# A change to a kernel

A Trainium2 kernel in raw Bass. Each change is traced through the code before it is run; then its result is given, and at the end why.

## The inputs

From the reference program:

~~~python
kernel_name = 'mk_adaln_d2_jaxref_r8_1eb60a'
~~~

The reference program's inputs, by name, type and shape:

~~~text
L0_attn_x: float32 [1, 2048, 128]
L0_attn_Wq: float32 [128, 128]
L0_attn_Wk: float32 [128, 128]
L0_attn_Wv: float32 [128, 128]
L0_attn_Wo: float32 [128, 128]
L0_attn_Wbet: float32 [128, 16]
L0_attn_Wf: float32 [128, 16]
L0_attn_norm_w: float32 [128]
L0_ffn_qw: float32 [128, 128]
L0_ffn_qb: float32 [128]
L0_ffn_kw: float32 [128, 32]
L0_ffn_kb: float32 [32]
L0_ffn_vw: float32 [128, 32]
L0_ffn_vb: float32 [32]
L0_ffn_ow: float32 [128, 128]
L0_ffn_ob: float32 [128]
L0_ffn_gate_w: float32 [128, 8]
L0_ffn_w1: float32 [8, 128, 256]
L0_ffn_w2: float32 [8, 256, 128]
L0_ffn_norm1_w: float32 [128]
L0_ffn_norm2_w: float32 [128]
L0_c: float32 [1, 128]
L0_wmod: float32 [128, 768]
L1_attn_Wq: float32 [8, 128, 128]
L1_attn_bq: float32 [8, 128]
L1_attn_Wk: float32 [8, 128, 128]
L1_attn_bk: float32 [8, 128]
L1_attn_Wv: float32 [8, 128, 128]
L1_attn_bv: float32 [8, 128]
L1_attn_Wo: float32 [8, 128, 128]
L1_attn_bo: float32 [8, 128]
L1_attn_ln1_s: float32 [8, 128]
L1_attn_ln1_b: float32 [8, 128]
L1_attn_Wf1: float32 [8, 128, 512]
L1_attn_bf1: float32 [8, 512]
L1_attn_Wf2: float32 [8, 512, 128]
L1_attn_bf2: float32 [8, 128]
L1_attn_ln2_s: float32 [8, 128]
L1_attn_ln2_b: float32 [8, 128]
L1_ffn_gate_w: float32 [8, 128]
L1_ffn_w1: float32 [8, 128, 352]
L1_ffn_w2: float32 [8, 352, 128]
L1_ffn_w3: float32 [8, 128, 352]
L1_c: float32 [1, 128]
L1_wmod: float32 [128, 768]
~~~

## The kernel

This version passes the check below. Parts that the changes do not touch are left out, as marked.

~~~python
import math
import struct
from contextlib import ExitStack
import concourse.bass as bass
from concourse import mybir
F32 = mybir.dt.float32
BF16 = mybir.dt.bfloat16
I32 = mybir.dt.int32
ALU = mybir.AluOpType
ACT = mybir.ActivationFunctionType
AX = mybir.AxisListType
P = 128
T = 2048
D = 128
NT = T // P
CH = 512
NC = T // CH
TPC = CH // P
# ... lines 19 to 22 left out
NB, FB = 8, 512
# ... lines 24 to 34 left out
def build(nc, A, out):
    ctx = ExitStack()
    with ctx:
# ... lines 38 to 41 left out
        PS = ctx.enter_context(nc.psum_tensor("PS", [P, 8, CH], F32))
# ... lines 43 to 46 left out
        HT = sb("HT", [P, T])
        ident = sb("ident", [P, P])
# ... lines 49 to 59 left out
        lnz1 = sb("lnz1", [P, 1])
# ... lines 61 to 70 left out
        def norm_set(tag, **kw):
            s = {n: sem(f"s_{n}{tag}") for n in ("stat", "rstd", "normed", "normg", "turned", "feat", "tok") if n not in kw}
# ... lines 73 to 82 left out
        def cs(c):
            return slice(CH * c, CH * c + CH)
        def norm_stats(v, chain, S_, src, c, eps, rms):
            for t in tiles(c):
                last = v.bn_stats(st[:, t, :], src[:, t, :])
# ... lines 88 to 97 left out
        def norm_rstd(g, chain, S_, k, c, rms):
# ... lines 99 to 102 left out
            g.tensor_tensor(nb[:, a], nm1[:, a], rs[:, a], ALU.mult).then_inc(S_["rstd"], 1)
        def norm_pow(g, S_, k, c):
            g.wait_ge(S_["stat"], upto(k, c))
            g.tensor_tensor(rs[:, ts_(c)], vh[:, ts_(c)], mhalf[:, ts_(c)], ALU.pow).then_inc(S_["rstd"], 1)
        def v_norm_apply(v, S_, src, k, c):
            v.wait_ge(S_["rstd"], upto(k, c))
            for t in tiles(c):
                last = v.tensor_scalar(XN[:, t, :], src[:, t, :], ag[:, t, 0:1], rs[:, t:t + 1], ALU.subtract, ALU.mult)
            last.then_inc(S_["normed"], 1)
        def norm_apply(a, S_, src, k, c):
            a.wait_ge(S_["rstd"], upto(k, c))
            for t in tiles(c):
                last = a.activation(XN[:, t, :], src[:, t, :], ACT.Identity, scale=rs[:, t:t + 1],
                                    bias=nb[:, t:t + 1])
            last.then_inc(S_["normed"], 1)
        def norm_turn(pe, S_, k, c, free=None):
# ... lines 119 to 122 left out
            for j, t in enumerate(tiles(c)):
                last = pe.transpose(PS[:, 7, P * j:P * j + P], XN[:, t, :], ident[:, :])
            last.then_inc(S_["turned"], 1)
        def norm_feat(a, S_, k, c, scale, bias):
            a.wait_ge(S_["turned"], upto(k, c))
            return a.activation(HT[:, cs(c)], PS[:, 7, :], ACT.Identity, scale=scale, bias=bias).then_inc(S_["feat"], 1)
        def norm_tok(v, chain, S_, k, c, scale, bias):
            v.wait_ge(S_["normg"], upto(k, c))
            a = ts_(c)
            m = v.tensor_tensor(H[:, a, :], XN[:, a, :], scale.unsqueeze(1).to_broadcast([P, TPC, D]), ALU.mult)
            if bias is not None:
                chain.link(m)
                m = v.tensor_tensor(H[:, a, :], H[:, a, :], bias.unsqueeze(1).to_broadcast([P, TPC, D]), ALU.add)
# ... lines 136 to 216 left out
        def g_pre(g, chain):
            chain.link(g.memset(ident[:, :], 0.0))
# ... lines 219 to 221 left out
            g.memset(lnz1[:, :], -0.5 * math.log(1e-6))
            g.memset(mhalf[:, :], -0.5)
            chain.link(g.memset(eps1[:, :], 1e-6))
            g.affine_select(out=ident[:, :], in_=ident[:, :], compare_op=ALU.not_equal, fill=1.0,
# ... lines 226 to 241 left out
        def pe_turn_x(pe, c):
# ... lines 243 to 246 left out
            for j, t in enumerate(tiles(c)):
                last = pe.transpose(PS[:, 6 + c % 2, P * j:P * j + P], XN[:, t, :], ident[:, :])
            last.then_inc(SM["turned"], 1)
        def pe_qkv(pe, c):
            pe.wait_ge(s_w0, 7 * 16)
            pe.wait_ge(SM["feat"], c + 1)
            for s in tiles(c):
# ... lines 254 to 256 left out
                pe.matmul(PS[:, s % 4, 0:NQ + D], HT[:, P * s:P * s + P], WC[:, :], start=True, stop=True).then_inc(s_amm, 1)
# ... lines 258 to 269 left out
        def act_feat_x(a, c):
            a.wait_ge(SM["turned"], c + 1)
            a.wait_ge(s_modv, 1)
            a.activation(HT[:, cs(c)], PS[:, 6 + c % 2, :], ACT.Identity, scale=modc[:, 0, 1:2], bias=modc[:, 0, 0:1]).then_inc(SM["feat"], 1)
# ... lines 274 to 408 left out
        def act_state(a):
            for s in range(NT):
                for x in range(2):
                    a.wait_ge(s_state, hx(s, x))
                    for h in range(HH * x, HH * x + HH):
                        n = 2 * D + H0 + h
                        last = a.activation(AS[:, :, h, :], SS[s % 2][:, :, h, :], ACT.Copy, scale=SG[:, s, n:n + 1])
# ... lines 416 to 433 left out
        def pe_w(pe, s, x):
            pe.wait_ge(s_pr, hx(s, x))
            for i in range(HD):
                pe.matmul(PS[:, x, 0:HH * SCOL], ident[:, :], PR[:, i, heads(x), :].rearrange("p h c -> p (h c)"), start=i == 0, stop=False,
                          skip_group_check=True)
            pe.matmul(PS[:, x, 0:HH * SCOL].rearrange("p (h c) -> p h c", h=HH)[:, :, 0:HD], ident[:, :],
                      V0[:, s, HH * HD * x:HH * HD * (x + 1)].rearrange("p (h c) -> p h c", h=HH),
                      start=False, stop=True, skip_group_check=True).then_inc(s_w, 1)
        def pe_o(pe, s, x):
# ... lines 443 to 445 left out
            for i in range(HD):
                last = pe.matmul(PS[:, 2 + s % 2, HH * SCOL * x:HH * SCOL * (x + 1)], ident[:, :],
# ... lines 448 to 458 left out
        def pe_spread(pe, k):
# ... lines 460 to 464 left out
            for n in range(4):
# ... lines 466 to 472 left out
                last = pe.transpose(PS[:, 4 + k % 4, P * n:P * n + P], m, ident[:, :])
            last.then_inc(s_rt, 1)
        def pe_chain(pe):
# ... lines 476 to 484 left out
            for j in range(HD):
                last = pe.transpose(PS[:, j // 4, P * (j % 4):P * (j % 4) + P], SH[:, :, j], ident[:, :])
# ... lines 487 to 495 left out
        def act_spread(a, k):
            a.wait_ge(s_rt, k + 1)
            a.wait_ge(s_qs, hx(NT - 2, 1))
            a.activation(big[:, CH * k:CH * k + CH], PS[:, 4 + k % 4, :], ACT.Copy).then_inc(s_ra, 1)
# ... lines 500 to 512 left out
        def v_chain(v, chain):
# ... lines 514 to 516 left out
            for k in range(0, NR, 2):
# ... lines 518 to 522 left out
                v.tensor_copy(big[:, CH * k:CH * k + CH], PS[:, 4 + k % 4, :]).then_inc(s_rv, 1)
# ... lines 524 to 536 left out
        def pe_corr(pe, s):
# ... lines 538 to 540 left out
            pe.matmul(o, ident[:, :], O[:, s, :, 0:HD], start=True, stop=False, skip_group_check=True)
            pe.wait_ge(s_cp, s + 1)
            for j in range(n):
                last = pe.matmul(o, ident[:, :], CP[s % 3][:, j, :, :].rearrange("p h c -> p (h c)"), start=False, stop=j == n - 1,
                                 skip_group_check=True)
            last.then_inc(s_cs, 1)
        def pe_turn_o(pe, c):
# ... lines 548 to 550 left out
            for j, t in enumerate(tiles(c)):
                last = pe.transpose(PS[:, c % 2, P * j:P * j + P], Y[:, t, :], ident[:, :])
            last.then_inc(s_ot, 1)
        def pe_proj_o(pe, c):
# ... lines 555 to 557 left out
            for j, t in enumerate(tiles(c)):
                last = pe.matmul(PS[:, 2 + c % 2, P * j:P * j + P], HT[:, P * t:P * t + P], Wo0[:, :], start=True, stop=True)
# ... lines 560 to 577 left out
        def act_ht(a, c):
            a.wait_ge(s_ot, c + 1)
            a.activation(HT[:, cs(c)], PS[:, c % 2, :], ACT.Copy).then_inc(s_otc, 1)
# ... lines 581 to 659 left out
        KP = tmpb[:, 3 * T:3 * T + 3 * CH].rearrange("p (a n) -> p a n", a=3)
        PB = tmpb[:, 0:4 * T].bitcast(F32).rearrange("p (b j n) -> p b j n", b=2, j=REP)
        AO = tmpb[:, 4 * T:6 * T].bitcast(F32).rearrange("p (s d) -> p s d", s=NT)
        PV = sb("PV", [P, CH], F32, b0)
# ... lines 664 to 748 left out
        def g_sel(g, chain):
            g.memset(SELQ[:, :, :, :], 0.0)
            chain.link(g.memset(SELK[:, :, :], 0.0))
            for c in range(NC):
                last = g.tensor_copy(kf[32 * c:32 * c + 32, :], ident[32 * c:32 * c + 32, 32 * c:32 * c + HD])
            chain.link(last)
            for n, (a, b) in enumerate(TERMS):
                g.tensor_copy(SELQ[:, a, :, :].rearrange("r j (x n i) -> r j x n i", x=2, n=HD)[:, :, :, n, :],
                              ident[0:32, 0:32].rearrange("r (j x i) -> r j x i", j=2, x=2))
# ... lines 758 to 761 left out
        def v_kones(v, chain):
            v.wait_ge(s_const, 1)
            k2 = kones[:, 1:3]
            chain.link(v.tensor_reduce(k2, ident[:, :].rearrange("p (x q) -> p x q", x=2)[:, :, SK:SK + HD], AX.X, ALU.add))
            chain.link(v.tensor_reduce(kones[:, 0:1], k2, AX.X, ALU.add))
            v.sem_inc(s_kone, 1)
        def g_gqa_pre(g, chain):
            chain.link(g.memset(VS[:, :, :, :], 0.0))
            g.tensor_copy(identb[:, :], ident[:, :]).then_inc(s_const2, 1)
# ... lines 771 to 783 left out
        def pe_turn_q(pe, c):
# ... lines 785 to 788 left out
            for j, t in enumerate(tiles(c)):
                last = pe.transpose(PS[:, 7 - 2 * (c % 2), P * j:P * j + P], XN[:, t, :], ident[:, :])
            last.then_inc(SM["turned"], 1)
        def pe_proj_k(pe, c):
            pe.matmul(PS[32 * c:32 * c + 32, 4, :], gw["kw"][:, :], HT[:, cs(c)], start=True, stop=True,
                      tile_position=(0, 32 * c)).then_inc(s_b0k, 1)
        def pe_proj_q(pe, c):
            if c >= 2:
                pe.wait_ge(s_q32, c - 1)
            pe.matmul(PS[:, c % 2, :], gw["qw"][:, :], HT[:, cs(c)], start=True, stop=True).then_inc(s_b0q, 1)
        def pe_proj_v(pe, c):
            for t in tiles(c):
                last = pe.matmul(PS[:, 6, 32 * t:32 * t + 32], HT[:, P * t:P * t + P], gw["vw"][:, :], start=True, stop=True)
# ... lines 802 to 823 left out
        def act_stack(a, n):
            what, c, jj = STK[n]
            a.wait_ge(s_stk, n + 1)
            if what == "q":
                a.activation(QST[:, jj, cs(c)], PS[:, 2 + n % 2, :], ACT.Identity, bias=zero1[:, 0:1]).then_inc(s_stkc, 1)
            else:
                a.activation(KST[:, 0, cs(c)], PS[:, 2 + n % 2, :], ACT.Identity, bias=kones[:, 0:1]).then_inc(s_stkc, 1)
# ... lines 831 to 852 left out
        def act_q32(a, c):
            a.wait_ge(s_b0q, c + 1)
            a.activation(yq[:, cs(c)], PS[:, c % 2, :], ACT.Identity, bias=gw["qb"][:, 0:1]).then_inc(s_q32, 1)
        def act_gqa_pre(a):
# ... lines 857 to 859 left out
            for c in range(NC):
                a.wait_ge(SM["turned"], upto(1, c))
                a.activation(HT[:, cs(c)], PS[:, 7 - 2 * (c % 2), :], ACT.Identity, scale=modc[:, 0, 4:5],
                             bias=modc[:, 0, 3:4]).then_inc(SM["feat"], 1)
# ... lines 864 to 868 left out
            a.activation(PV[:, :], PS[:, 4, :], ACT.Identity, bias=gw["kb"][:, 0:1]).then_inc(s_k32, 1)
# ... lines 870 to 893 left out
        def v_split(v, chain, x, q, done, n):
            v.tensor_copy(q(0), x).then_inc(done, 1)
            v.wait_ge(done, n + 1)
            chain.link(v.tensor_tensor(x, x, q(0), ALU.subtract))
            v.tensor_copy(q(1), x).then_inc(done, 1)
            v.wait_ge(done, n + 2)
            v.tensor_tensor(q(2), x, q(1), ALU.subtract).then_inc(done, 1)
# ... lines 901 to 916 left out
        def pe_job(pe, job):
# ... lines 918 to 925 left out
            if what == "max":
# ... lines 927 to 931 left out
                for x in range(2):
                    r = slice(64 * x, 64 * x + SK)
                    pe.matmul(PS[:, b + x, :], QST[r, 2 * g + jj, CH * qc + P * t:CH * qc + P * t + P], KST[r, g, cs(kc)],
# ... lines 935 to 938 left out
            elif what == "turn_ao":
                pe.wait_ge(s_ao, NU - NC + u + 1)
                for j, t in enumerate(tiles(u)):
                    m = pe.transpose(PS[:, b, P * j:P * j + P], AO[:, t, :], ident[:, :])
# ... lines 943 to 948 left out
            elif what == "turn_n":
                pe.wait_ge(SM["normed"], upto(2, u))
                pe.sem_inc(SM["normg"], 1)
                for j, t in enumerate(tiles(u)):
                    m = pe.transpose(PS[:, b, P * j:P * j + P], XN[:, t, :], ident[:, :])
                m.then_inc(s_mjob, 2)
                pe.sem_inc(SM["turned"], 1)
            elif what == "logits":
                pe.wait_ge(R0["s_in"], 16)
                pe.wait_ge(SM["feat"], upto(2, u))
                for j, t in enumerate(tiles(u)):
                    m = pe.matmul(PS[:, b, E0 * j:E0 * j + E0], HT[:, P * t:P * t + P], gate0[:, :], start=True, stop=True)
                m.then_inc(s_mjob, 2)
            else:
                for t in range(TPC):
                    m = pe.transpose(PS[:, b, P * t:P * t + P], PV[:, P * t:P * t + P], ident[:, :])
                m.then_inc(s_mjob, 2)
        def v_job(v, chain, job):
# ... lines 967 to 992 left out
            elif what == "ow":
# ... lines 994 to 1000 left out
                if u != 0:
                    for c in ((0, 1) if u == 1 else (u,)):
                        v.wait_ge(SM["rstd"], upto(2, c))
                        v.tensor_tensor(XN[:, ts_(c), :], Y[:, ts_(c), :], rs[:, ts_(c)].unsqueeze(2).to_broadcast([P, TPC, D]),
                                        ALU.mult).then_inc(SM["normed"], 1)
            elif what == "turn_n":
                v.tensor_scalar(HT[:, cs(u)], PS[:, b, :], gw["n1c"][:, 0:1], None, ALU.mult).then_inc(SM["feat"], 1)
# ... lines 1008 to 1042 left out
        def pe_values(pe, u, kt, half):
# ... lines 1044 to 1047 left out
            h = slice(CH // 2 * half, CH // 2 * (half + 1))
# ... lines 1049 to 1093 left out
        def act_gqa(a):
            for u in range(NU):
                for kt in range(NT):
# ... lines 1097 to 1100 left out
                    for j in range(REP):
                        at = UI * u + REP * kt + j
                        a.wait_ge(s_qk, at + 1)
                        a.activation(PB[:, kt % 2, j, :], PS[:, at % 3, :], ACT.Exp, scale=HD ** -0.5).then_inc(s_exp, 1)
# ... lines 1105 to 1116 left out
        def router(tag, stack, E, nth):
# ... lines 1118 to 1122 left out
            r["scr"] = nc.dram_tensor(f"scr_w{tag}", (NT, E, P), F32).ap()
# ... lines 1124 to 1129 left out
        def v_top2(v, chain, r):
            L, t, m, k = r["L"], r["t"], r["m"], r["k"]
            for n, one in enumerate(("one", "two")):
                src = L
                if n:
                    chain.link(v.tensor_scalar(r["u"][:, :, :], r["one"][:, :, :], -1e30, None, ALU.mult))
                    chain.link(v.tensor_tensor(r["u"][:, :, :], r["u"][:, :, :], L[:, :, :], ALU.add))
                    src = r["u"]
                chain.link(v.tensor_reduce(m[:, :], src[:, :, :], AX.X, ALU.max))
                chain.link(v.tensor_tensor(t[:, :, :], src[:, :, :], bc(m[:, :]), ALU.is_equal))
# ... lines 1140 to 1142 left out
        def pe_weights(pe, r):
            pe.wait_ge(r["s_w"], r["nth"])
            pe.transpose(PS[:, 5, 0:P], r["wt"][:, :, :].rearrange("p s e -> p (s e)"), ident[:, :]).then_inc(r["s_tr"], 1)
# ... lines 1146 to 1161 left out
        HID = sb("HID", [P, 4, CH], F32, c0)
# ... lines 1163 to 1205 left out
        def pe_route0(pe, r):
            pe.wait_ge(r["s_cnt"], 1)
            pe.matmul(PS[:, 6, 0:8], below[:, :], r["two"][:, 0, :], start=True, stop=True).then_inc(r["s_cntd"], 1)
            for _ in range(3):
                pe.matmul(PS[:, 7, :], ident[:, :], HT[:, cs(0)], start=True, stop=True)
# ... lines 1211 to 1217 left out
        def sp_row(sp, r, e, k):
            src = r["scr"].rearrange("s e p -> e s p")
            src = src[e] if isinstance(e, int) else src[bass.ds(e, 1), :, :].rearrange("e s p -> (e s) p")
            sp.dma_start(SB[:, k, :, :], src.partition_broadcast(P)).then_inc(s_sb0[k], 16)
# ... lines 1222 to 1234 left out
        def pe_sums0(pe):
            for c in range(NC):
                pe.matmul(PS[:, c, :], ident[:, :], HT[:, cs(c)], start=True, stop=False, skip_group_check=True)
            pe.sem_inc(s_hfree, 4)
        def pe_row(pe, r):
            pe.wait_ge(r["s_pd"], r["nth"])
            for c in range(NC):
                for j, t in enumerate(tiles(c)):
                    last = pe.matmul(PS[:, 4 + c, P * j:P * j + P], ident[:, E0 * t:E0 * t + 1].to_broadcast([P, P]), r["wtT"][:, :],
# ... lines 1244 to 1258 left out
        def pe_pair0(pe, out_at):
            for i in range(2 * IT + 3):
                if i < 2 * IT:
# ... lines 1262 to 1266 left out
                    pe.matmul(PS[:, 4 + i % 4, :], W1[:, k, P * m:P * m + P], HT[:, cs(c)], start=True, stop=True).then_inc(s_h, 1)
# ... lines 1268 to 1280 left out
        def pe_back0(pe, c):
            pe.wait_ge(s_oc, c + 1)
            for j, t in enumerate(tiles(c)):
                last = pe.transpose(PS[:, BACK0[c], P * j:P * j + P], OT[:, P * t:P * t + P], ident[:, :])
# ... lines 1285 to 1330 left out
            x2(0)
            for c in range(1, NC):
                x2(c)
                v_norm_apply(v, S4, X, 4, c - 1)
            v_norm_apply(v, S4, X, 4, NC - 1)
        def v_moe0(v):
            with v.Fori(0, E0 // 2):
                for i in range(2 * IT):
                    k, c = i // IT, i % IT // M0
                    if i % IT == 0:
                        v.wait_ge(s_sb0[k], 16)
                    v.wait_ge(s_g, i + 1)
                    v.tensor_tensor(HID[:, i % 4, :], HID[:, i % 4, :], SB[:, k, ts_(c), :].rearrange("p t n -> p (t n)"),
                                    ALU.mult).then_inc(s_hid, 1)
                for s in s_sb0:
                    v.sem_inc(s, -16)
                v.sem_inc(s_g, -2 * IT)
        def pe_back(pe, OT):
            for c in range(NC):
                pe.wait_ge(s_oc, NC + c + 1)
                for j, t in enumerate(tiles(c)):
                    last = pe.transpose(PS[:, 4 + c, P * j:P * j + P], OT[:, P * t:P * t + P], ident[:, :])
                last.then_inc(s_ott, 1)
        def act_back(a, OT, hfree, scale):
            a.wait_ge(hfree, 4)
            for c in range(NC):
                a.activation(OT[:, cs(c)], PS[:, c, :], ACT.Identity, scale=scale).then_inc(s_oc, 1)
        c0.close()
        d0 = ExitStack()
        G2B = sb("G2B", [P, CH], F32, d0)
        Y1, Y2 = sb("Y1", [P, CH], F32, d0), sb("Y2", [P, CH], F32, d0)
        N1, N2 = sb("N1", [P, TPC, D], F32, d0), sb("N2", [P, TPC, D], F32, d0)
        BS = sb("BS", [P, 2, TPC, 6], F32, d0)
        BA = sb("BA", [P, 2, TPC, 2], F32, d0)
        VE = sb("VE", [P, 2, TPC], F32, d0)
        RR = sb("RR", [P, 2, TPC], F32, d0)
        X1 = sb("X1", [P, 2, CH], F32, d0)
        HF = sb("HF", [P, KF, CH], F32, d0)
        EK, RK = sb("EK", [P, NC, CH], F32, d0), sb("RK", [P, NC, CH], F32, d0)
        Q1 = sb("Q1", [P, T], F32, d0)
        ZR = sb("ZR", [P, NC, CH], F32, d0)
        acc = sb("acc", [P, 2, 3], F32, d0)
        KS = sb("KS", [P, 2], F32, d0)
        KR, KG = sb("KR", [P, 1], F32, d0), sb("KG", [P, 1], F32, d0)
        GB = sb("GB", [P, 1], F32, d0)
        WO2 = sb("WO2", [P, D], F32, d0)
        s_lw = [sem(f"s_lw{k}") for k in range(2)]
        s_k, s_v, s_q = sem("s_k"), sem("s_v"), sem("s_q")
        s_kr, s_ks, s_qe = sem("s_kr"), sem("s_ks"), sem("s_qe")
        s_p, s_vv = sem("s_p"), sem("s_vv")
        s_wb, s_bm, s_bo = sem("s_wb"), sem("s_bm"), sem("s_bo")
        s_wo, s_g1, s_y1, s_t1, s_ep1 = sem("s_wo"), sem("s_g1"), sem("s_y1"), sem("s_t1"), sem("s_ep1")
        s_r1, s_n1, s_u1, s_bx1 = sem("s_r1"), sem("s_n1"), sem("s_u1"), sem("s_bx1")
        s_f1, s_hf, s_f2, s_g2 = sem("s_f1"), sem("s_hf"), sem("s_f2"), sem("s_g2")
        s_y2, s_t2, s_ep2, s_r2 = sem("s_y2"), sem("s_t2"), sem("s_ep2"), sem("s_r2")
        s_n2, s_u2, s_bx2, s_ga = sem("s_n2"), sem("s_u2"), sem("s_bx2"), sem("s_ga")
# ... lines 1387 to 1395 stand in the diff
                sp.dma_start(WA[:, k, j, :], A["L1_attn_" + w][b]).then_inc(s_lw[k], 16)
            sp.dma_start(WF1[:, k, :], A["L1_attn_Wf1"][b]).then_inc(s_lw[k], 16)
            sp.dma_start(WF2[:, k, :, :], A["L1_attn_Wf2"][b].rearrange("(m f) d -> f m d", f=P)).then_inc(s_lw[k], 16)
            for j, w in enumerate(COLS):
                sp.dma_start(CL[:, k, j:j + 1], A["L1_attn_" + w][b].rearrange("(p a) -> p a", a=1)).then_inc(s_lw[k], 16)
            for m in range(KF):
                sp.dma_start(CL[:, k, BF1 + m:BF1 + m + 1],
                             A["L1_attn_bf1"][b, P * m:P * m + P].rearrange("(p a) -> p a", a=1)).then_inc(s_lw[k], 16)
        def sp_blocks(sp):
            for e in range(E1):
                sp.dma_start(gate1[:, e:e + 1], A["L1_ffn_gate_w"][e].rearrange("(p a) -> p a", a=1)).then_inc(R1["s_in"], 16)
            for b in range(2, NB):
                sp.wait_ge(s_bx2, NC * (b - 1))
                sp_block(sp, b)
        def col(b, j):
            return CL[:, b % 2, j:j + 1]
        def pe_in(pe, b, j, c, bank, done, *free):
            pe.wait_ge(*((s_bx2, NC * (b - 1) + c + 1) if b else (S4["feat"], c + 1)))
            for f in free:
                pe.wait_ge(*f)
            pe.matmul(PS[:, bank, :], WA[:, b % 2, j, :], HT[:, cs(c)], start=True, stop=True).then_inc(done, 1)
        KBANK, VBANK, QBANK, OBANK = (1, 3, 4, 3), (5, 1, 2, 6), (0, 2, 0, 4), (7, 5, 3, 4)
        def pe_k(pe, b, c, *free):
            pe_in(pe, b, 0, c, KBANK[c], s_k, *free)
        def pe_v(pe, b, c, *free):
            pe_in(pe, b, 1, c, VBANK[c], s_v, *free)
# ... lines 1422 to 1446 stand in the diff
        def pe_f1(pe, b, m):
            n = NC * b + m
            pe.wait_ge(s_bx1, n + 1)
            for j in range(KF):
                if j >= 2:
                    pe.wait_ge(s_hf, KF * n + j - 1)
                pe.matmul(PS[:, 3 + j % 2, :], WF1[:, b % 2, P * j:P * j + P], X1[:, n % 2, :], start=True, stop=True).then_inc(s_f1, 1)
        def pe_f2(pe, b, m, js):
            n = NC * b + m
            for j in js:
                pe.wait_ge(s_hf, KF * n + j + 1)
                f = pe.matmul(PS[:, 5, :], WF2[:, b % 2, j, :], HF[:, j, :], start=(j == 0), stop=(j == KF - 1))
            if js[-1] == KF - 1:
                f.then_inc(s_f2, 1)
        def pe_body(pe, b):
            n = NC * b
            pe.wait_ge(s_wb, b + 1)
# ... lines 1464 to 1476 stand in the diff
                    pe_f2(pe, b, m, range(KF))
                    pe_u1(pe, n + m + 1)
                    if m:
                        pe_u2(pe, n + m - 1)
                    if m + 2 < NC:
                        pe_t1(pe, n + m + 2)
                    elif b < NB - 1:
                        pe.wait_ge(s_lw[(b + 1) % 2], LW * ((b + 1) // 2 + 1))
                        pe_q(pe, b + 1, 0)
                else:
                    if b == NB - 1:
                        pe_out1(pe, 0)
                    pe_f2(pe, b, m, range(KF // 2))
                    pe_u2(pe, n + m - 1)
                    pe_f2(pe, b, m, range(KF // 2, KF))
                    if b < NB - 1:
                        pe_k(pe, b + 1, 0)
                    else:
                        pe_out1(pe, 1)
                pe_t2(pe, n + m)
            if b < NB - 1:
                pe_inputs(pe, b + 1)
            else:
                pe_turn1(pe, 0)
                pe_out1(pe, 2)
                pe_logits1(pe, 0)
                pe_turn1(pe, 1)
                pe_u2(pe, n + NC - 1)
                pe_logits1(pe, 1)
                pe_out1(pe, 3)
                pe_turn1(pe, 2)
                pe_logits1(pe, 2)
                pe_turn1(pe, 3)
                pe_logits1(pe, 3)
        def pe_out1(pe, c):
            pe.wait_ge(s_bx2, NC * (NB - 1) + c + 1)
            if c == 3:
                pe.wait_ge(s_x3, 1)
            for j in range(TPC):
                x = pe.transpose(PS[:, c % 3, P * j:P * j + P], HT[:, CH * c + P * j:CH * c + P * j + P], ident[:, :])
            x.then_inc(s_bxt, 1)
        def pe_turn1(pe, c):
            pe.wait_ge(SM["normed"], upto(5, c))
            if c >= 2:
                pe.wait_ge(SM["feat"], upto(5, c - 2))
            for j, t in enumerate(tiles(c)):
                x = pe.transpose(PS[:, 3 + c % 2, P * j:P * j + P], XN[:, t, :], ident[:, :])
            x.then_inc(SM["turned"], 1)
        def pe_logits1(pe, c):
            pe.wait_ge(R1["s_in"], 16 + 16 * E1)
            pe.wait_ge(SM["feat"], upto(5, c))
            for t in tiles(c):
                x = pe.matmul(PS[:, 5, E1 * t:E1 * t + E1], HT[:, P * t:P * t + P], gate1[:, :], start=True, stop=True)
            if c == NC - 1:
                x.then_inc(R1["s_mm"], 1)
        def pe_inputs(pe, b):
            n = NC * b
            if b == 0:
                norm_turn(pe, S4, 4, 1, (S4["feat"], 1))
            pe_q(pe, b, 1)
            pe_k(pe, b, 1)
# ... lines 1538 to 1544 stand in the diff
            if b == 0:
                norm_turn(pe, S4, 4, 3, (S4["feat"], 3))
            pe_v(pe, b, 1, (s_kr, n + 1))
            pe_k(pe, b, 3, (s_kr, n + 3))
            pe_q(pe, b, 3, (s_kr, n + 3))
            pe_v(pe, b, 2, (s_qe, n + 2))
            pe_v(pe, b, 3)
            for _ in range(WARM):
                pe.matmul(PS[:, 7, :], WA[:, b % 2, 0, :], HT[:, cs(0)], start=True, stop=True)
        def pe_blocks(pe):
            pe.wait_ge(s_lw[0], LW)
            norm_turn(pe, S4, 4, 0)
            pe_q(pe, 0, 0)
            pe_k(pe, 0, 0)
            pe_inputs(pe, 0)
            for b in range(NB):
                pe_body(pe, b)
        KGROUPS = (slice(0, 1), slice(1, 3), slice(3, 4))
        def act_k(a, b, g):
            c = KGROUPS[g]
            n = c.stop - c.start
            x = PS[:, KBANK[c.start]:KBANK[c.start] + n, :]
            a.wait_ge(s_k, NC * b + c.stop)
            a.activation(EK[:, c, :], x, ACT.Exp, bias=col(b, BK))
            a.activation(RK[:, c, :], x, ACT.Relu, bias=col(b, BK)).then_inc(s_kr, n)
        def act_qe(a, b, c):
            a.wait_ge(s_q, NC * b + c + 1)
            return a.activation(Q1[:, cs(c)], PS[:, QBANK[c], :], ACT.Exp, bias=col(b, BQ))
        def act_qr(a, b, c):
            a.wait_ge(s_q, NC * b + c + 1)
# ... lines 1575 to 1581 stand in the diff
        def act_inputs(a, chain, b):
            n = NC * b
            a.preload_act_table_set("natural_log_exp_and_others")
            if b == 0:
                act_feat4(a, 0)
                act_qr(a, b, 0)
            act_qe(a, b, 0).then_inc(s_qe, 1)
            act_k(a, b, 0)
            if b == 0:
                act_feat4(a, 1)
            act_qe(a, b, 1)
            act_qr(a, b, 1).then_inc(s_qe, 1)
            if b == 0:
                act_feat4(a, 2)
            act_k(a, b, 1)
            if b:
                act_x2(a, b - 1, NC - 1)
            act_qe(a, b, 2)
            if b == 0:
                act_feat4(a, 3)
            act_k(a, b, 2)
            act_qr(a, b, 2).then_inc(s_qe, 1)
            act_qe(a, b, 3)
            act_qr(a, b, 3).then_inc(s_qe, 1)
            a.wait_ge(s_ks, b + 1)
            for h in range(2):
                a.wait_ge(s_p, n + 2 * h + 2)
                c = slice(2 * CH * h, 2 * CH * h + 2 * CH)
                last = a.activation(Q1[:, c], Q1[:, c], ACT.Ln, scale=KS[:, 1:2], bias=tiny1[:, 0:1])
            chain.link(last)
            a.preload_act_table_set("gelu_apprx_tanh_and_others")
# ... lines 1613 to 1628 stand in the diff
            act_v(a, b, 1)
            act_g1(a, b, 0)
            act_v(a, b, 2)
            act_g1(a, b, 1)
            act_v(a, b, 3)
            act_g1(a, b, 2)
            act_g1(a, b, 3)
            act_x1(a, b, 0)
            for m in range(NC):
                n = NC * b + m
                for j in range(KF):
                    a.wait_ge(s_f1, KF * n + j + 1)
                    a.activation(HF[:, j, :], PS[:, 3 + j % 2, :], ACT.Gelu_apprx_tanh, bias=col(b, BF1 + j)).then_inc(s_hf, 1)
                if m == NC - 1:
                    act_x2(a, b, m - 1)
                    if b < NB - 1:
# ... lines 1645 to 1651 stand in the diff
                    if m:
                        act_x2(a, b, m - 1)
        def act_blocks(a, chain):
            act_inputs(a, chain, 0)
            for b in range(NB):
                act_body(a, b)
                if b < NB - 1:
                    act_inputs(a, chain, b + 1)
                else:
                    act_feat1(a, 0)
                    act_feat1(a, 1)
                    act_x2(a, b, NC - 1)
                    act_feat1(a, 2)
                    act_feat1(a, 3)
        def act_feat1(a, c):
            a.wait_ge(SM["turned"], upto(5, c))
            a.activation(HT[:, cs(c)], PS[:, 3 + c % 2, :], ACT.Identity, scale=modc[:, 1, 4:5], bias=modc[:, 1, 3:4]).then_inc(SM["feat"], 1)
        def v_k(v, chain, b, g):
            c = KGROUPS[g]
            v.wait_ge(s_kr, NC * b + c.stop)
            chain.link(v.scalar_tensor_tensor(out=RK[:, c, :], in0=EK[:, c, :], scalar=1.0, in1=RK[:, c, :],
                                              op0=ALU.min, op1=ALU.add, accum_out=acc[:, 1, g:g + 1]))
        def v_kv(v, b, g):
            c = KGROUPS[g]
            v.wait_ge(s_v, NC * b + c.stop)
            return v.scalar_tensor_tensor(out=EK[:, c, :], in0=PS[:, VBANK[c.start]:VBANK[c.start] + c.stop - c.start, :],
                                          scalar=col(b, BV), in1=RK[:, c, :],
                                          op0=ALU.add, op1=ALU.mult, accum_out=acc[:, 0, g:g + 1])
        def v_p(v, chain, b, c):
            v.wait_ge(s_qe, NC * b + c + 1)
            chain.link(v.tensor_scalar(Q1[:, cs(c)], Q1[:, cs(c)], -1.0, 1.0, ALU.add, ALU.add))
            v.scalar_tensor_tensor(out=Q1[:, cs(c)], in0=ZR[:, c, :], scalar=1.0, in1=Q1[:, cs(c)],
                                   op0=ALU.add, op1=ALU.min).then_inc(s_p, 1)
        def v_inputs(v, chain, b):
            n = NC * b
            if b:
                v_stats(v, chain, 1, 6, s_t2, s_ep2, n - 1)
            v_p(v, chain, b, 0)
            if b:
                v_apply(v, 1, 6, N2, s_r2, s_u2, s_n2, n - 1)
            v_k(v, chain, b, 0)
            v_p(v, chain, b, 1)
            v_k(v, chain, b, 1)
            v_kv(v, b, 0)
            v_k(v, chain, b, 2)
            v.tensor_reduce(KS[:, 1:2], acc[:, 1, :], AX.X, ALU.add).then_inc(s_ks, 1)
            v_p(v, chain, b, 2)
            v_p(v, chain, b, 3)
            v.wait_ge(s_ks, b + 1)
            chain.link(v.tensor_scalar(KR[:, :], KS[:, 1:2], 1e-30, None, ALU.max))
            v.reciprocal(KR[:, :], KR[:, :])
            for g in (1, 2):
                kv = v_kv(v, b, g)
            chain.link(kv)
            chain.link(v.tensor_reduce(KS[:, 0:1], acc[:, 0, :], AX.X, ALU.add))
            chain.link(v.tensor_scalar(KG[:, :], KS[:, 0:1], KR[:, 0:1], 0.5, ALU.mult, ALU.mult))
            v.tensor_scalar(WO2[:, :], WA[:, b % 2, 3, :], KG[:, 0:1], None, ALU.mult).then_inc(s_wb, 1)
            v.wait_ge(s_bm, b + 1)
# ... lines 1710 to 1744 stand in the diff
                if m:
                    v_stats(v, chain, 1, 6, s_t2, s_ep2, n + m - 1)
                if m + 2 < NC:
                    v_y1(v, b, m + 2)
                if m + 1 < NC:
                    v_apply(v, 0, 1, N1, s_r1, s_u1, s_n1, n + m + 1)
                if m:
                    v_apply(v, 1, 6, N2, s_r2, s_u2, s_n2, n + m - 1)
                if b == NB - 1 and m == NC - 1:
                    v_out1(v, chain, 0)
# ... lines 1755 to 1763 stand in the diff
            for b in range(NB):
                if b == NB - 1:
                    v.wait_ge(s_lw[b % 2], LW * (b // 2 + 1))
                    v.tensor_scalar(CL[:, b % 2, C2:B2 + 1], CL[:, b % 2, C2:B2 + 1], modc[:, 1, 2:3], None, ALU.mult).then_inc(s_ga, 1)
                v_body(v, chain, b)
                if b < NB - 1:
                    v_inputs(v, chain, b + 1)
                else:
                    v_stat1(v, chain, 1)
                    v_stats(v, chain, 1, 6, s_t2, s_ep2, NC * NB - 1)
                    v_norm_apply(v, SM, X, 5, 1)
                    v_apply(v, 1, 6, N2, s_r2, s_u2, s_n2, NC * NB - 1)
                    v_out1(v, chain, 2)
                    v_stat1(v, chain, 2)
                    v_out1(v, chain, 3)
                    v_stat1(v, chain, 3)
                    v_norm_apply(v, SM, X, 5, 2)
                    v_norm_apply(v, SM, X, 5, 3)
        def v_out1(v, chain, c):
            v.wait_ge(s_bxt, c + 1)
            chain.link(v.tensor_tensor(X[:, ts_(c), :], X[:, ts_(c), :], PS[:, c % 3, :].rearrange("p (t d) -> p t d", t=TPC), ALU.add))
            v.sem_inc(s_x3, 1)
        def v_stat1(v, chain, c):
            norm_stats(v, chain, SM, X, c, 1e-5, False)
        def g_blocks(g):
            def g1(n):
                g.wait_ge(s_ep1, n + 1)
                g.tensor_tensor(RR[:, 0, :], VE[:, 0, :], mhalf[:, 0:TPC], ALU.pow).then_inc(s_r1, 1)
            def g2(n):
                g.wait_ge(s_ep2, n + 1)
                g.tensor_tensor(RR[:, 1, :], VE[:, 1, :], mhalf[:, 0:TPC], ALU.pow).then_inc(s_r2, 1)
            for b in range(NB):
                n = NC * b
                g1(n)
                for m in range(NC):
                    if m + 1 < NC:
                        g1(n + m + 1)
                    if m:
                        g2(n + m - 1)
                if b == NB - 1:
                    norm_pow(g, SM, 5, 0)
                    norm_pow(g, SM, 5, 1)
                g2(n + NC - 1)
            norm_pow(g, SM, 5, 2)
            norm_pow(g, SM, 5, 3)
        d0.close()
        e0 = ExitStack()
        R1 = router("1", e0, E1, 2)
        HTILES = [(m, min(P, F1 - m)) for m in range(0, F1, P)]
        M1 = len(HTILES)
        IT1 = NC * M1
        G1 = sb("G1", [P, 2, F1], F32, e0)
        G3 = sb("G3", [P, 2, F1], F32, e0)
        G2 = sb("G2", [P, 2, M1, D], F32, e0)
        SB1 = sb("SB1", [P, 2, NT, P], F32, e0)
        XS = sb("XS", [P, 2, CH], F32, e0)
        HG = sb("HG", [P, 4, CH], F32, e0)
        OT1 = sb("OT1", [P, T], F32, e0)
        zero = sb("zero", [P, CH], F32, e0)
        s_zero = sem("s_zero")
        s_gwfree, s_sb1free = sem("s_gwfree"), sem("s_sb1free")
        s_xs, s_xsfree = sem("s_xs"), sem("s_xsfree")
        s_z3 = sem("s_z3")
        EW1 = 16 * 4
        def v_route1(v, chain, r):
            v_logits(v, chain, r)
            chain.link(v.tensor_reduce(r["m"][:, :], r["L"][:, :, :], AX.X, ALU.max))
            chain.link(v.tensor_tensor(r["wt"][:, :, :], r["L"][:, :, :], bc(r["m"][:, :]), ALU.subtract))
            v.sem_inc(r["s_l"], 1)
            v_top2(v, chain, r)
            chain.link(v.tensor_tensor(r["one"][:, :, :], r["one"][:, :, :], r["two"][:, :, :], ALU.add))
            v.wait_ge(r["s_p"], r["nth"])
# ... lines 1836 to 1852 left out
        def sp_row1(sp, e, k):
            src = R1["scr"].rearrange("s e p -> e s p")[bass.ds(e, 1), :, :].rearrange("e s p -> (e s) p")
            sp.dma_start(SB1[:, k, :, :], src.partition_broadcast(P)).then_inc(s_sb0[k], 16)
# ... lines 1856 to 1868 left out
        def g_moe1(g, chain):
            with g.Fori(0, E1 // 2):
                n = chain.n
                for k in range(2):
                    g.wait_ge(s_sb0[k], 16)
                    for c in range(NC):
                        i = NC * k + c
                        g.wait_ge(s_xsfree, i + 1)
                        chain.link(g.tensor_tensor(XS[:, c % 2, :], HT[:, cs(c)],
# ... lines 1878 to 1884 left out
        def pe_sums1(pe):
            pe.wait_ge(s_zero, 1)
            for c in range(NC):
                pe.matmul(PS[:, c, :], ident[:, :], zero[:, :], start=True, stop=False, skip_group_check=True)
# ... lines 1889 to 1963 left out
        def _(g):
# ... lines 1965 to 1974 left out
            g.wait_ge(SM["rstd"], 2 * NC)
# ... lines 1976 to 1984 left out
            for c in range(NC):
                g.wait_ge(s_sq3, c + 1)
                if c == 0:
                    g.sem_inc(SM["rstd"], NC)
# ... lines 1989 to 2018 left out
        def _(pe):
# ... lines 2020 to 2029 left out
            pe.sem_inc(SM["turned"], NC)
# ... lines 2031 to 2082 left out
~~~

## The check

Each version is built for the chip and then run in the instruction-level simulator with its race detector on. The run must end, and the outputs must be finite and agree with the reference within bounds. A version can fail by a data race, a semaphore race, a deadlock, NaN or inf, wrong values, a read of memory that it has not written, or a refusal by the build. The simulator fills memory that was never written with NaN and refuses most reads of bytes that still belong to an earlier tile.

## Change 1, to the kernel above

~~~diff
--- before.py
+++ after.py
@@ -1387,9 +1387,16 @@
         s_bxt, s_x3 = sem("s_bxt"), sem("s_x3")
         COLS = ("bq", "bk", "bv", "ln1_s", "ln1_b", "ln2_s", "ln2_b", "bo", "bf2")
         BQ, BK, BV, C1, B1, C2, B2, BO, BF2, BF1 = range(10)
-        WARM = 6
+        WARM = 5
+        HC = CH // 2
         LW = (4 + 2 + len(COLS) + KF) * 16
         EPS_Z = 1e-6
+        def upto1(n):
+            return n + n // NC + 2
+        def counts(side):
+            return upto2 if side else upto1
+        def upto2(n):
+            return n + 1
         def sp_block(sp, b):
             k = b % 2
             for j, w in enumerate(("Wk", "Wv", "Wq", "Wo")):
@@ -1422,25 +1429,45 @@
         def pe_q(pe, b, c, *free):
             pe_in(pe, b, 2, c, QBANK[c], s_q, *free)
         def pe_wo(pe, b, c):
-            pe.wait_ge(s_vv, NC * b + c + 1)
+            if c == 0:
+                pe.wait_ge(s_vv, upto1(NC * b) - 1)
+                pe.matmul(PS[:, OBANK[0], 0:HC], WO2[:, :], Q1[:, 0:HC], start=True, stop=True).then_inc(s_wo, 1)
+                pe.wait_ge(s_vv, upto1(NC * b))
+                pe.matmul(PS[:, OBANK[0], HC:CH], WO2[:, :], Q1[:, HC:CH], start=True, stop=True).then_inc(s_wo, 1)
+                return
+            pe.wait_ge(s_vv, upto1(NC * b + c))
             pe.matmul(PS[:, OBANK[c], :], WO2[:, :], Q1[:, cs(c)], start=True, stop=True).then_inc(s_wo, 1)
         def pe_turn(pe, bank, src, done):
             for j in range(TPC):
                 x = pe.transpose(PS[:, bank, P * j:P * j + P], src[:, P * j:P * j + P], ident[:, :])
             x.then_inc(done, 1)
+        def pe_turn_halves(pe, bank, src, ready, count, done):
+            pe.wait_ge(ready, count - 1)
+            for j in range(TPC):
+                if j == TPC // 2:
+                    x.then_inc(done, 1)
+                    pe.wait_ge(ready, count)
+                x = pe.transpose(PS[:, bank, P * j:P * j + P], src[:, P * j:P * j + P], ident[:, :])
+            x.then_inc(done, 1)
         def flat(N):
             return N[:, :, :].rearrange("p t d -> p (t d)")
         def pe_t1(pe, n):
-            pe.wait_ge(s_y1, n + 1)
+            if n % NC == 0:
+                pe_turn_halves(pe, 1, Y1, s_y1, upto1(n), s_t1)
+                return
+            pe.wait_ge(s_y1, upto1(n))
             pe_turn(pe, 1, Y1, s_t1)
         def pe_u1(pe, n):
-            pe.wait_ge(s_n1, n + 1)
+            if n % NC == 0:
+                pe_turn_halves(pe, 2, flat(N1), s_n1, upto1(n), s_u1)
+                return
+            pe.wait_ge(s_n1, upto1(n))
             pe_turn(pe, 2, flat(N1), s_u1)
         def pe_t2(pe, n):
-            pe.wait_ge(s_y2, n + 1)
+            pe.wait_ge(s_y2, upto2(n))
             pe_turn(pe, 6, Y2, s_t2)
         def pe_u2(pe, n):
-            pe.wait_ge(s_n2, n + 1)
+            pe.wait_ge(s_n2, upto2(n))
             if n:
                 pe.wait_ge(s_bx2, n)
             pe_turn(pe, 7, flat(N2), s_u2)
@@ -1464,13 +1491,13 @@
             pe.wait_ge(s_qe, n + NC)
             pe.matmul(PS[:, 0, 0:1], WO2[:, :], oneP[:, :], start=True, stop=True).then_inc(s_bm, 1)
             pe_wo(pe, b, 0)
+            pe_t1(pe, n)
             pe_wo(pe, b, 1)
-            pe_t1(pe, n)
             pe_wo(pe, b, 2)
             pe_wo(pe, b, 3)
             pe_u1(pe, n)
             pe_t1(pe, n + 1)
-            pe.wait_ge(s_g1, n + NC)
+            pe.wait_ge(s_g1, upto1(n + NC - 1))
             for m in range(NC):
                 pe_f1(pe, b, m)
                 if m < NC - 1:
@@ -1538,7 +1565,7 @@
             if b == 0:
                 norm_turn(pe, S4, 4, 2, (S4["feat"], 2))
             pe_k(pe, b, 2)
-            pe_v(pe, b, 0, *([(s_g2, n)] if b else []))
+            pe_v(pe, b, 0, *([(s_g2, upto2(n - 1))] if b else []))
             pe_q(pe, b, 2, (s_qe, n + 1))
             if b:
                 pe_u2(pe, n - 1)
@@ -1575,7 +1602,7 @@
             return a.activation(ZR[:, c, :], PS[:, QBANK[c], :], ACT.Relu, bias=col(b, BQ))
         def act_x2(a, b, c):
             n = NC * b + c
-            a.wait_ge(s_u2, n + 1)
+            a.wait_ge(s_u2, upto2(n))
             if b == NB - 1:
                 a.wait_ge(s_ga, 1)
             a.activation(HT[:, cs(c)], PS[:, 7, :], ACT.Identity, scale=col(b, C2), bias=col(b, B2)).then_inc(s_bx2, 1)
@@ -1613,16 +1640,35 @@
         def act_feat4(a, c):
             norm_feat(a, S4, 4, c, modc[:, 1, 1:2], modc[:, 1, 0:1])
         def act_v(a, b, c):
+            if c == 0:
+                a.activation(Q1[:, 0:HC], Q1[:, 0:HC], ACT.Tanh, scale=0.5, bias=lnz1[:, 0:1]).then_inc(s_vv, 1)
+                a.activation(Q1[:, HC:CH], Q1[:, HC:CH], ACT.Tanh, scale=0.5, bias=lnz1[:, 0:1]).then_inc(s_vv, 1)
+                return
             a.activation(Q1[:, cs(c)], Q1[:, cs(c)], ACT.Tanh, scale=0.5, bias=lnz1[:, 0:1]).then_inc(s_vv, 1)
         def act_g1(a, b, c):
-            a.wait_ge(s_wo, NC * b + c + 1)
+            if c == 0:
+                a.wait_ge(s_wo, upto1(NC * b) - 1)
+                a.wait_ge(s_bo, b + 1)
+                a.activation(ZR[:, 0, 0:HC], PS[:, OBANK[0], 0:HC], ACT.Gelu_apprx_tanh, bias=GB[:, 0:1]).then_inc(s_g1, 1)
+                a.wait_ge(s_wo, upto1(NC * b))
+                a.activation(ZR[:, 0, HC:CH], PS[:, OBANK[0], HC:CH], ACT.Gelu_apprx_tanh, bias=GB[:, 0:1]).then_inc(s_g1, 1)
+                return
+            a.wait_ge(s_wo, upto1(NC * b + c))
             a.wait_ge(s_bo, b + 1)
             a.activation(ZR[:, c, :], PS[:, OBANK[c], :], ACT.Gelu_apprx_tanh, bias=GB[:, 0:1]).then_inc(s_g1, 1)
         def act_x1(a, b, c):
             n = NC * b + c
-            a.wait_ge(s_u1, n + 1)
+            if c == 0:
+                if n >= 2:
+                    a.wait_ge(s_y2, upto2(n - 1 - 1))
+                a.wait_ge(s_u1, upto1(NC * b) - 1)
+                a.activation(X1[:, n % 2, 0:HC], PS[:, 2, 0:HC], ACT.Identity, scale=col(b, C1), bias=col(b, B1))
+                a.wait_ge(s_u1, upto1(n))
+                a.activation(X1[:, n % 2, HC:CH], PS[:, 2, HC:CH], ACT.Identity, scale=col(b, C1), bias=col(b, B1)).then_inc(s_bx1, 1)
+                return
+            a.wait_ge(s_u1, upto1(n))
             if n >= 2:
-                a.wait_ge(s_y2, n - 1)
+                a.wait_ge(s_y2, upto2(n - 1 - 1))
             a.activation(X1[:, n % 2, :], PS[:, 2, :], ACT.Identity, scale=col(b, C1), bias=col(b, B1)).then_inc(s_bx1, 1)
         def act_body(a, b):
             act_v(a, b, 0)
@@ -1645,7 +1691,7 @@
                         act_qr(a, b + 1, 0)
                 a.wait_ge(s_f2, n + 1)
                 if n:
-                    a.wait_ge(s_y2, n)
+                    a.wait_ge(s_y2, upto2(n - 1))
                 a.activation(G2B[:, :], PS[:, 5, :], ACT.Gelu_apprx_tanh, bias=col(b, BF2)).then_inc(s_g2, 1)
                 if m < NC - 1:
                     act_x1(a, b, m + 1)
@@ -1710,35 +1756,47 @@
             v.tensor_scalar(GB[:, :], PS[:, 0, 0:1], col(b, BO), None, ALU.add).then_inc(s_bo, 1)
         def v_y1(v, b, c):
             n = NC * b + c
-            v.wait_ge(s_g1, n + 1)
+            if c == 0:
+                if n:
+                    v.wait_ge(s_t1, upto1(n - 1))
+                v.wait_ge(s_g1, upto1(NC * b) - 1)
+                v.tensor_tensor(Y1[:, 0:HC], ZR[:, 0, 0:HC], HT[:, 0:HC], ALU.add).then_inc(s_y1, 1)
+                v.wait_ge(s_g1, upto1(n))
+                v.tensor_tensor(Y1[:, HC:CH], ZR[:, 0, HC:CH], HT[:, HC:CH], ALU.add).then_inc(s_y1, 1)
+                return
+            v.wait_ge(s_g1, upto1(n))
             if n:
-                v.wait_ge(s_t1, n)
+                v.wait_ge(s_t1, upto1(n - 1))
             v.tensor_tensor(Y1[:, :], ZR[:, c, :], HT[:, cs(c)], ALU.add).then_inc(s_y1, 1)
-        def v_stats(v, chain, side, bank, turned, done, n):
-            v.wait_ge(turned, n + 1)
+        def v_stats(v, chain, side, bank, turned, done, n, halves=False):
+            v.wait_ge(turned, counts(side)(n) - (1 if halves else 0))
             for j in range(TPC):
+                if halves and j == TPC // 2:
+                    v.wait_ge(turned, counts(side)(n))
                 x = v.bn_stats(BS[:, side, j, :], PS[:, bank, P * j:P * j + P])
             chain.link(x)
             for j in range(TPC):
                 x = v.bn_aggr(BA[:, side, j, :], BS[:, side, j, :])
             chain.link(x)
             v.tensor_scalar(VE[:, side, :], BA[:, side, :, 1], 1e-6, None, ALU.add).then_inc(done, 1)
-        def v_apply(v, side, bank, N, rstd, used, done, n):
+        def v_apply(v, side, bank, N, rstd, used, done, n, halves=False):
             v.wait_ge(rstd, n + 1)
             if n:
-                v.wait_ge(used, n)
+                v.wait_ge(used, counts(side)(n - 1))
             for j in range(TPC):
                 x = v.tensor_scalar(N[:, j, :], PS[:, bank, P * j:P * j + P], BA[:, side, j, 0:1], RR[:, side, j:j + 1],
                                     ALU.subtract, ALU.mult)
+                if halves and j == TPC // 2 - 1:
+                    x.then_inc(done, 1)
             x.then_inc(done, 1)
         def v_first(v, chain, n):
-            v_stats(v, chain, 0, 1, s_t1, s_ep1, n)
+            v_stats(v, chain, 0, 1, s_t1, s_ep1, n, n % NC == 0)
         def v_body(v, chain, b):
             n = NC * b
             v_y1(v, b, 0)
             v_first(v, chain, n)
             v_y1(v, b, 1)
-            v_apply(v, 0, 1, N1, s_r1, s_u1, s_n1, n)
+            v_apply(v, 0, 1, N1, s_r1, s_u1, s_n1, n, True)
             for m in range(NC):
                 if m + 1 < NC:
                     v_first(v, chain, n + m + 1)
@@ -1755,9 +1813,9 @@
                     v_stat1(v, chain, 0)
                     v_out1(v, chain, 1)
                     v_norm_apply(v, SM, X, 5, 0)
-                v.wait_ge(s_g2, n + m + 1)
+                v.wait_ge(s_g2, upto2(n + m))
                 if n + m:
-                    v.wait_ge(s_t2, n + m)
+                    v.wait_ge(s_t2, upto2(n + m - 1))
                 v.tensor_tensor(Y2[:, :], G2B[:, :], X1[:, (n + m) % 2, :], ALU.add).then_inc(s_y2, 1)
         def v_blocks(v, chain):
             v_inputs(v, chain, 0)
~~~

### Trace

1. The hunks, in order.
- H1: `WARM` goes from 6 to 5. New: `HC = 256`, `upto1(n) = n + n // 4 + 2`, `upto2(n) = n + 1`, `counts`.
- H2: `pe_wo` for c = 0 becomes two matmuls into the halves of bank `OBANK[0]` = 7, with two waits on `s_vv` and two increments of `s_wo`. `pe_turn_halves` serves `pe_t1` (bank 1, `s_y1`, `s_t1`) and `pe_u1` (bank 2, `s_n1`, `s_u1`) when n % 4 == 0. `pe_t2` and `pe_u2` use `upto2`.
- H3: `pe_t1(pe, n)` moves ahead of `pe_wo(pe, b, 1)`, and the `s_g1` wait becomes `upto1(n + 3)`.
- H4, H5: the `s_g2` and `s_u2` waits use `upto2`.
- H6: `act_v` (Q1, `s_vv`), `act_g1` (bank 7, ZR, `s_g1`) and `act_x1` (bank 2, X1, `s_bx1`) are halved for c = 0.
- H7: the `s_y2` wait uses `upto2`.
- H8: `v_y1` (Y1, `s_y1`), `v_stats` (bank 1) and `v_apply` (N1, `s_n1`) are halved.
- H9: the `s_g2` and `s_t2` waits use `upto2`.

2. Do the `upto2` rewrites keep their values? `upto2(n)` = n+1, `upto2(n - 1)` = n, `upto2(n - 1 - 1)` = n-1, `upto2(n + m - 1)` = n+m. Each equals the old literal. One dummy matmul fewer into bank 7 changes no result, since `pe_wo` starts afresh with `start=True`.

3. Does `upto1` count the increments? `s_vv`, `s_wo`, `s_g1`, `s_y1`, `s_t1`, `s_n1` and `s_u1` now get five per block, two of them for chunk 0. After chunk n the total is (n+1) + (n//4+1) = n + n//4 + 2. For n = 0, 1, 3 this gives 2, 3, 5; for n = 4 it gives 7 with the half at 6; for n = 16 it gives 22; for n = 31 it gives 40 = 8 × 5. `upto1(n - 1)` at n = 4 is 5, the full count of block 0. `s_bx1`, `s_ep1` and `s_r1` still get one per chunk, and their waits of n+1 agree. Each semaphore keeps a single incrementing engine.

4. Does moving `pe_t1` close a cycle? `pe_t1(0)` waits `s_y1` ≥ 1, which needs `s_g1` ≥ 1, which needs `act_g1(0)`. The printed part of `act_body` runs `act_v(a, b, 1)` and then `act_g1(a, b, 0)`, which waits on `s_wo` ≥ 1, then 2, and on `s_bo`. PE has issued both `pe_wo(0)` halves before `pe_t1`. `s_bo` follows `s_bm`, whose matmul is also earlier. `act_g1(1)` waits `s_wo` ≥ 3, given by `pe_wo(1)` after `pe_t1(0)`, and `pe_t1(0)` needs nothing from `act_g1(1)`. No deadlock arises. Lines 1627-1628 sit between the hunk and the printed text only as `act_body`'s head and `act_v(a, b, 0)`, both shown.

5. Is bank 1 free for the earlier `pe_t1`? Bank 1 is `KBANK[0]` and `VBANK[1]`. Its last reader is `v_kv(v, b, 1)`, which precedes the `s_wb` increment through `chain.link(kv)`, and `pe_body` opens with `pe.wait_ge(s_wb, b + 1)`. The move crosses no wait that protected bank 1.

6. Bank 7, `pe_wo` against `act_g1`, with b = 0.
- PE: wait `s_vv` ≥ 1, matmul A into `PS[:, 7, 0:256]`, `s_wo` = 1; wait `s_vv` ≥ 2, matmul B into `PS[:, 7, 256:512]`, `s_wo` = 2.
- ACT queue: `act_v(0)` half 0, half 1, `act_v(1)`, wait `s_wo` ≥ 1, wait `s_bo` ≥ 1, Gelu reading `PS[:, 7, 0:256]`.

Is that Gelu ordered after matmul B? Its waits cover matmul A (`upto1(0) - 1` = 1) and the `GB` write. The `GB` write follows `s_bm`, a matmul issued before A. Neither wait includes B. In the other direction, B waits only on `s_vv` ≥ 2, which the Tanh gives, not the Gelu. So a TensorE write and a ScalarE read of bank 7, both on all 128 partitions, have no semaphore between them.

The Trainium skill, "PSUM — Partial Sum Buffer", states that two engines on one bank and quadrant at once raise `PSUM_COLLISION` even at different addresses, and that PSUM must be guarded by bank × quadrant. The columns are disjoint, and `start=True` on B clears bits, not data, so A's values survive. The bank conflict remains. `act_v(1)` makes B likely to finish first in time, but that is timing, not order.

7. Bank 1, `pe_turn_halves` against `v_stats`, with n = 0.
- PE: wait `s_y1` ≥ 1, transposes j = 0, 1, `s_t1` = 1; wait `s_y1` ≥ 2, transposes j = 2, 3 into columns 256:512, `s_t1` = 2.
- DVE: `v_y1` half 0, half 1, then `v.wait_ge(turned, counts(side)(n) - 1)` = 1, then `bn_stats` of `PS[:, 1, 0:128]` and `PS[:, 1, 128:256]`.

Those two reads wait for `s_t1` ≥ 1 only. Transposes 2 and 3 are released by the second `v_y1` add, which is the DVE instruction just ahead of the reads. The two streams are therefore unordered on bank 1 and close in time. This is a second conflict, at n = 0, 4, …, 28.

8. Bank 2, `pe_u1` against `act_x1`, with n = 0. PE writes columns 0:256, sets `s_u1` = 1, waits `s_n1` ≥ 2 and writes 256:512. ACT waits `upto1(NC * b) - 1` = 1 and reads `PS[:, 2, 0:HC]`. Nothing ties this read to transposes 2 and 3. It is a third conflict of the same form.

9. The SBUF halves. `Q1[:, 0:HC]` is written by the first Tanh and read by A after `s_vv` ≥ 1; `Q1[:, HC:CH]` is read by B after 2. `ZR[:, 0, 0:HC]` is read after `s_g1` ≥ `upto1(4b) - 1`. `Y1[:, 0:HC]` is read by transposes 0 and 1 (128 columns each) after `s_y1` ≥ count-1, and is rewritten only after `s_t1` ≥ `upto1(n - 1)`; at n = 1 this is 2, both halves. `N1[:, 0:2, :]` is signalled at j = 1 and rewritten after `s_u1` ≥ `upto1(n - 1)`. The `X1` slot keeps its `s_y2` wait ahead of the first half, and `s_bx1` rides the second activation, behind the first on ScalarE's queue with the same operand form. Every half is written before it is read, and the arithmetic per element is unchanged.

10. Legality. Each new matmul has 256 fp32 columns inside one bank. Each `then_inc` in `pe_turn_halves` and `v_apply` lands on a distinct instruction (j = 1 and j = 3). No tensor is added, so a refusal by the build is not expected.

11. Weighing. The counts are consistent, no cycle forms, and values would be right at the address level. Three PSUM banks now carry a TensorE write unordered against a ScalarE or VectorE read of the other half. The lack of order holds on every schedule from block 0 on. Bank 7 in step 6 is met first; bank 1 in step 7 is the likeliest to overlap in time. The forecast is a data race reported as a PSUM bank conflict.

Verdict before the run: it fails with a data race (chance of passing: 22 in 100).

### Result

The version failed with a data race.

~~~text
PsumBankConflict: PSUM bank conflict (core 0): Activation READ(PS) and the earlier PE WRITE(PS) both use PSUM bank 7, partitions 0-31, and nothing orders them: the earlier instruction is PE instruction #5332 and engine Activation is only synchronized with PE instructions through #5331.
Prior Instruction I-12511 :  PE Matmult wait:S[s_vv]>=2 out=[dt.float32@PS_set+3840:[[4096, 128], [1, 256]]] in=[dt.float32@Q1_set+256:[[2048, 128], [1, 256]], dt.float32@WO2_set:[[128, 128], [1, 128]]] start_tensor_calc=True stop_tensor_calc=True tile_size=(128, 128) tile_position=(0, 0)  update:S[s_wo]++1
Current Instruction I-4441 : ACT Activation wait:S[s_bo]>=1 out=[dt.float32@ZR_set:[[2048, 128], [1, 256]]] in=[dt.float32@PS_set+3584:[[4096, 128], [1, 256]], dt.float32@GB_set:[[1, 128], [1, 1]], 1, 0] func=ActivationFunctionType.Gelu_apprx_tanh  update:S[s_g1]++1
~~~

## Trying a fix

Step 6 found this: PE #5332 is the second `pe_wo` half, released by `s_vv` >= 2, while the Gelu into `ZR` is covered only through #5331. Steps 7 and 8 name the same slip on banks 1 and 2. Each first reader needs the full count.

~~~diff
--- before.py
+++ after.py
@@ -1648,5 +1648,5 @@
         def act_g1(a, b, c):
             if c == 0:
-                a.wait_ge(s_wo, upto1(NC * b) - 1)
+                a.wait_ge(s_wo, upto1(NC * b))
                 a.wait_ge(s_bo, b + 1)
                 a.activation(ZR[:, 0, 0:HC], PS[:, OBANK[0], 0:HC], ACT.Gelu_apprx_tanh, bias=GB[:, 0:1]).then_inc(s_g1, 1)
@@ -1662,5 +1662,5 @@
                 if n >= 2:
                     a.wait_ge(s_y2, upto2(n - 1 - 1))
-                a.wait_ge(s_u1, upto1(NC * b) - 1)
+                a.wait_ge(s_u1, upto1(n))
                 a.activation(X1[:, n % 2, 0:HC], PS[:, 2, 0:HC], ACT.Identity, scale=col(b, C1), bias=col(b, B1))
                 a.wait_ge(s_u1, upto1(n))
@@ -1791,5 +1791,5 @@
             x.then_inc(done, 1)
         def v_first(v, chain, n):
-            v_stats(v, chain, 0, 1, s_t1, s_ep1, n, n % NC == 0)
+            v_stats(v, chain, 0, 1, s_t1, s_ep1, n)
         def v_body(v, chain, b):
             n = NC * b
~~~

All PE writes to banks 7, 1 and 2 now precede their first reader, while both halves of `Q1`, `ZR`, `Y1` and `N1` are still handed over separately. PE issues both `pe_wo` halves before `pe_t1`, and the producers of both transpose halves precede the widened waits, so no cycle forms. No count changes. The remaining risk is an ordering fault elsewhere, from the moved `pe_t1`, that the first report hid; the printed waits show none. Chance of passing: 88 in 100.

The patched version passed the check.

The pass confirms that the three widened waits together leave no reported fault; the patched version was not run on a chip. The hunks for banks 1 and 2 were not tested alone. The patch cures the fault, giving up the first reader's overlap with PE's second half; a second half in another free bank could keep it.

## Why change 1 failed

The Trainium skill, "PSUM — Partial Sum Buffer", gives the rule: two engines must be ordered per bank × quadrant, even on disjoint columns. Before the change one matmul filled the bank for chunk 0, and its `s_wo` increment covered the whole of it before the Gelu read.

A chip is harmed whenever the two overlap in time: the skill reports `PSUM_COLLISION`, status 1004, and mostly wrong data for colliding reads.

The trace in hindsight. Step 6 decided it, and step 11 ranked it first. The counts of step 3 recompute: 2, 3, 5, 7, 22, 40. The report agrees with the remark in step 6 that timing is not order: the matmul is reported as the earlier instruction, and the missing order is objected to all the same. The conflicts of steps 7 and 8 on banks 1 and 2 were not reported, since the run stopped earlier. Step 5 rested on `chain.link`, whose definition is left out.

To carry over. When a PSUM tile is split into halves so that a reader starts on the first half while TensorE writes the second, check that the halves lie in different banks or quadrants, or that waits order the read and the second write in one direction: the first read waits for the last write into that bank and quadrant, or the second write waits for the first read. Disjoint columns of one bank do not separate two engines.
